# A change to a kernel

A Trainium2 kernel in raw Bass. Each change is traced through the code before it is run; then its result is given, and at the end why.

## The inputs

The reference program's inputs, by name, type and shape:

~~~text
x: float32 [3125, 160]
src: int32 [100000]
dst: int32 [100000]
edge_attr_3: float32 [100000, 3]
edge_attr_4: float32 [100000, 4]
edge_attr_64: float32 [100000, 64]
edge_attr_8: float32 [100000, 8]
node_vec1: float32 [3125, 1]
L0_gnn_Wsc0: float32 [64, 64]
L0_gnn_Wsc1: float32 [32, 32]
L0_gnn_Wl1_0: float32 [64, 64]
L0_gnn_Wl1_1: float32 [32, 32]
L0_gnn_Wfc1: float32 [8, 64]
L0_gnn_Wfc2: float32 [64, 64]
L0_gnn_Wfc3: float32 [64, 192]
L0_gnn_Wl2_s: float32 [96, 64]
L0_gnn_Wl2_v: float32 [96, 32]
L0_gnn_Wa: float32 [96, 1]
L1_gnn_W_skip0: float32 [64, 96]
L1_gnn_W_skip1: float32 [32, 32]
L1_gnn_W_nl0: float32 [64, 64]
L1_gnn_W_nl1: float32 [32, 32]
L1_gnn_W_fc1: float32 [64, 64]
L1_gnn_W_fc2: float32 [64, 224]
L1_gnn_W_out_s: float32 [96, 96]
L1_gnn_W_out_v: float32 [128, 32]
~~~

## The kernel

This version passes the check below. Parts that the changes do not touch are left out, as marked.

~~~python
from contextlib import ExitStack
import concourse.bass as bass
from concourse import mybir
from concourse.alu_op_type import AluOpType as ALU
F32 = mybir.dt.float32
I32 = mybir.dt.int32
ACT = mybir.ActivationFunctionType
AX = mybir.AxisListType
N, E = 3125, 100000
FT = 5
P = 128
NT = -(-N // P)
NP = NT * P
NC = NT // FT
assert NT % FT == 0
S, V = 64, 32
D = S + 3 * V
G = 4
NGRP = -(-E // (P * G))
NGRP += NGRP % 2
TILES = NGRP * G
EP = TILES * P
GE = G * P
WIN = 24
SWEEP = -(-(N + 1) // WIN)
ACCW = max(NP, N + WIN, SWEEP * WIN)
NTAB = 4
ZROWS = -(-(N + P) // (NGRP // 2))
TROWS = NGRP // 2 * ZROWS
OW = 96 + 96
GW = S + 5 * V
W8 = 8
FW = 288
LW = OW + 1
ROW_PARTS = (range(0, 4), range(4, 7))
ROOT_AT = 10
CHUNK = (0, 32, 160)
WF2_PARTS = ((0, 0, 160, 32), (0, 32, 0, 64), (1, 0, 64, 96), (1, 96, 192, 32),
             (2, 0, 128, 32), (2, 32, 192, 32), (2, 64, 128, 32), (2, 96, 192, 32))
RP = 112
RT = TILES // RP
assert RP * RT == TILES
NPAIR = TILES // 2
EPS = 1e-5
def since(eng, sem, count):
    if not isinstance(count, int) or count > 0:
        eng.wait_ge(sem, count)
def settled(eng, sem, count, passed):
    since(eng, sem, count)
    if not isinstance(count, int):
        eng.sem_inc(passed, 1)
def steps(eng, total, body, first, unroll):
    first = min(-(-first // unroll) * unroll, total)
    last = max(first, total // unroll * unroll)
    for s in range(first):
        body(s, s // unroll, s % unroll)
    if last > first:
        with eng.Fori(first // unroll, last // unroll) as j:
            for r in range(unroll):
                body(j * unroll + r, j, r)
    for s in range(last, total):
        body(s, s // unroll, s % unroll)
def lagged(s, j, r, lag, unroll):
    return s - lag, j + (r - lag) // unroll, (r - lag) % unroll
def runs(u, total):
    return not isinstance(u, int) or 0 <= u < total
def gnn_kernel(nc, t, out):
    top = ExitStack()
    with top:
        def sb(ctx, name, shape, dt=F32):
            return ctx.enter_context(nc.sbuf_tensor(name, shape, dt))
        def pb(ctx, name, shape, dt=F32):
            return ctx.enter_context(nc.psum_tensor(name, shape, dt))
        def sem(ctx, name):
            return ctx.enter_context(nc.semaphore(name))
# ... lines 76 to 88 left out
        a_col = sb(top, "a_col", [P, NT])
        a2_col = sb(top, "a2_col", [P, NT])
        win_ok = sb(top, "win_ok", [P, 1], I32)
        mv = sb(top, "mv", [P, NT, 2])
        rstd = sb(top, "rstd", [P, NT])
        ntmp = sb(top, "ntmp", [P, 2, NT])
        wf1 = sb(top, "wf1", [P, P])
        wf2 = sb(top, "wf2", [P, 3, P])
# ... lines 97 to 101 left out
        def rows(dram, tile):
            return dram[bass.ds(tile * P, P), :]
        def tile_rows(dram, m):
            return dram[m * FT * P:(m + 1) * FT * P, :].rearrange("(a p) f -> p a f", p=P)
# ... lines 106 to 109 left out
        with ExitStack() as c1:
# ... lines 111 to 142 left out
            def _(sp):
                sp.dma_start(src_i[:, :], t["src_col"]).then_inc(idx_in, 16)
                sp.dma_start(dst_i[:, :], t["dst_col"]).then_inc(idx_in, 16)
                sp.dma_start(base_i[:, :], t["dst_first"][0:1, :].to_broadcast([P, NGRP])).then_inc(idx_in, 16)
                sp.dma_start(tile_i[:, :], t["tile_first"][0:1, :].to_broadcast([P, TILES])).then_inc(tile_in, 16)
                for k in range(G):
                    sp.dma_start(slot_i[32 * k:32 * k + 32, :],
                                 t["slot_first"][k:k + 1, :].to_broadcast([32, NGRP])).then_inc(tile_in, 16)
                sp.wait_ge(wn_zero, 1)
                sp.dma_start(w_s[:, 0, :], t["L0_gnn_Wl1_0"]).then_inc(wn_in, 16)
                sp.dma_start(w_s[:, 1, :], t["L0_gnn_Wsc0"]).then_inc(wn_in, 16)
                for c in range(3):
                    for k, name in enumerate(("L0_gnn_Wl1_1", "L0_gnn_Wsc1")):
                        sp.dma_start(w_v[V * c:V * c + V, k, V * c:V * c + V], t[name]).then_inc(wn_in, 16)
                sp.dma_start(xres[:, :, :], t["x_rows"]).then_inc(x_in, 16)
                ea3_rows = t["ea3_rows"].rearrange("(p a) c e -> p a c e", a=RT)
                sh_rows = t["sh_rows"].rearrange("(p a) c e -> p a c e", a=RT)
                sp.wait_ge(consts, 1)
                for a in range(RT):
                    sp.dma_start(sh_rows[:, a, 0, :], ones[0:RP, :]).then_inc(ones_out, 16)
                for h, tiles in enumerate(ROW_PARTS):
                    since(sp, dirs_out, 16 * len(ROW_PARTS[0]) * h)
                    for a in tiles:
                        sp.dma_start(dirs[:, a - tiles[0], :, :], ea3_rows[:, a, :, :]).then_inc(dirs_in, 16)
                    sp.wait_ge(dirs_ready, h + 1)
                    for a in tiles:
                        sp.dma_start(sh_rows[:, a, 1:4, :], dirs[:, a - tiles[0], :, :]).then_inc(dirs_out, 16)
                sp.wait_ge(dirs_out, 16 * RT)
                sp.wait_ge(ones_out, 16 * RT)
            @block.gpsimd
            def _(pool):
                pool.memset(w_v[:, :, :], 0.0).then_inc(wn_zero, 1)
                pool.memset(ones[:, :], 1.0).then_inc(consts, 1)
                pool.memset(ident[:, :], 0.0).then_inc(consts, 1)
                pool.iota(lane_i[:, :], pattern=[[0, 1]], base=0, channel_multiplier=1).then_inc(lane_ok, 1)
                for k in range(2):
                    pool.iota(rank_i[:, k:k + 1], pattern=[[0, 1]], base=(191 + k) << 23,
                              channel_multiplier=-(1 << 23)).then_inc(lane_ok, 1)
                pool.wait_ge(consts, 2)
                pool.affine_select(out=ident[:, :], in_=ident[:, :], compare_op=ALU.not_equal, fill=1.0,
                                   base=0, pattern=[[-1, P]], channel_multiplier=1).then_inc(consts, 1)
                pool.memset(acc_a[:, :, :], 0.0).then_inc(zeroed, 1)
                pool.memset(acc_b[:, :, :], 0.0).then_inc(zeroed, 1)
                pool.memset(acc_c[:, :, :], 0.0).then_inc(zeroed, 1)
                pool.wait_ge(consts, 3)
                pool.wait_ge(zeroed, 3)
            @block.tensor
            def _(pe):
                pe.wait_ge(wn_scaled, 2)
                pe.wait_ge(xt_in, 32)
                for u in range(NT):
                    r = u % 2
                    since(pe, f_ready, u - 1)
                    since(pe, res_ready, u - 1)
                    parts = ps_n[r][:, 0:320].rearrange("p (k f) -> p k f", k=2)
                    here = slice(u * P, u * P + P)
                    pe.matmul(parts[:, :, 0:S], xt_s[:, here], w_s2[:, :, :], start=True, stop=True)
                    pe.matmul(parts[:, :, S:D], xt_v[:, here], w_v2[:, :, :], start=True, stop=True).then_inc(n_ready, 1)
                pe.wait_ge(ext_done, 1)
                pe.wait_ge(consts, 1)
                pe.matmul(ps_e[:, 0:1], ones[:, :], ext[:, 2:3], start=True, stop=True).then_inc(cnt_ps, 1)
            @block.scalar
            def _(act):
                act.dma_start(xt_s[:, :], t["xt"][0:S, :]).then_inc(xt_in, 16)
                act.dma_start(xt_v[:, :], t["xt"][S:D, :]).then_inc(xt_in, 16)
                act.dma_start(a_col[:, :], t["a_col"]).then_inc(a_in, 16)
                act.wait_ge(wn_in, 16 * 8)
                act.activation(w_s2[:, :, :], w_s[:, :, :], ACT.Copy, scale=1.0 / 8.0).then_inc(wn_scaled, 1)
                act.activation(w_v2[:, :, :], w_v[:, :, :], ACT.Copy, scale=float(V) ** -0.5).then_inc(wn_scaled, 1)
                act.wait_ge(a_in, 16)
                for u in range(NT):
                    m, at = divmod(u, FT)
                    if u in (ROOT_AT, ROOT_AT + 9):
                        h = int(u > ROOT_AT)
                        act.wait_ge(dsq_done, h + 1)
                        act.activation(dirn[:, 1, 0:len(ROW_PARTS[h]), :], dirn[:, 0, 0:len(ROW_PARTS[h]), :],
                                       ACT.Sqrt).then_inc(droot_done, 1)
                    act.wait_ge(n_ready, u + 1)
                    if at == 0 and m >= 2:
                        act.wait_ge(f_out[m % 2], 16 * (m // 2))
                    act.activation(frow[:, m % 2, at, :], ps_n[u % 2][:, 0:D], ACT.Copy,
                                   scale=a_col[:, u:u + 1]).then_inc(f_ready, 1)
                    if at == FT - 1:
                        act.wait_ge(f_ready, u + 1)
                        act.dma_start(tile_rows(t["f0"], m),
                                      frow[:, m % 2, :, :]).then_inc(f_out[m % 2], 16)
                act.wait_ge(f_out[0], 16 * (-(-NT // FT // 2)))
                act.wait_ge(f_out[1], 16 * (NT // FT // 2))
            @block.vector
            def _(dve):
                done = [0]
                def link(ins):
                    done[0] += 1
                    ins.then_inc(dv, 1)
                    dve.wait_ge(dv, done[0])
# ... lines 238 to 245 left out
                dve.wait_ge(a_in, 16)
                dve.tensor_tensor(a2_col[:, :], a_col[:, :], a_col[:, :], ALU.mult)
                link(dve.tensor_reduce(ext[:, 0:1], rel_f[:, :], AX.X, ALU.max))
                link(dve.tensor_reduce(ext[:, 1:2], rel_f[:, :], AX.X, ALU.min))
                link(dve.tensor_scalar(ext[:, 0:1], ext[:, 0:1], float(WIN), None, ALU.is_ge))
                link(dve.tensor_scalar(ext[:, 1:2], ext[:, 1:2], 0.0, None, ALU.is_lt))
                link(dve.tensor_tensor(ext[:, 2:3], ext[:, 0:1], ext[:, 1:2], ALU.add))
                dve.wait_ge(tile_in, 16 * (1 + G))
# ... lines 254 to 257 left out
                link(dve.tensor_reduce(ext[:, 4:5], tile_f[:, :], AX.X, ALU.min))
                link(dve.tensor_scalar(ext[:, 3:4], ext[:, 3:4], float(W8), None, ALU.is_ge))
                link(dve.tensor_scalar(ext[:, 4:5], ext[:, 4:5], 0.0, None, ALU.is_lt))
                link(dve.tensor_tensor(ext[:, 3:4], ext[:, 3:4], ext[:, 4:5], ALU.add))
                dve.tensor_tensor(ext[:, 2:3], ext[:, 2:3], ext[:, 3:4], ALU.add).then_inc(ext_done, 1)
                link(dve.tensor_scalar(lane_i[:, :], lane_i[:, :], 2, W8 - 1, ALU.logical_shift_right, ALU.bitwise_and))
                link(dve.tensor_copy(lane_f[:, :], lane_i[:, :]))
                link(dve.tensor_copy(slot_f[:, :], slot_i[:, :]))
                link(dve.tensor_scalar(slot_f[:, :], slot_f[:, :], lane_f[:, 0:1], None, ALU.add))
                def row_squares(h):
                    n = len(ROW_PARTS[h])
                    sq, tmp = dirn[:, 0, 0:n, :], dirn[:, 1, 0:n, :]
                    dve.wait_ge(dirs_in, 16 * ROW_PARTS[h][-1] + 16)
                    link(dve.tensor_tensor(sq, dirs[:, 0:n, 0, :], dirs[:, 0:n, 0, :], ALU.mult))
                    link(dve.tensor_tensor(tmp, dirs[:, 0:n, 1, :], dirs[:, 0:n, 1, :], ALU.mult))
                def row_sums(h):
                    n = len(ROW_PARTS[h])
                    sq, tmp = dirn[:, 0, 0:n, :], dirn[:, 1, 0:n, :]
                    link(dve.tensor_tensor(sq, sq, tmp, ALU.add))
                    link(dve.tensor_tensor(tmp, dirs[:, 0:n, 2, :], dirs[:, 0:n, 2, :], ALU.mult))
                    dve.tensor_tensor(sq, sq, tmp, ALU.add).then_inc(dsq_done, 1)
                def row_inverse(h):
                    n = len(ROW_PARTS[h])
                    dve.wait_ge(droot_done, h + 1)
                    link(dve.reciprocal(dirr[:, 0, 0:n, :], dirn[:, 1, 0:n, :]))
                    link(dve.tensor_tensor(dirr[:, 1, 0:n, :], dirr[:, 0, 0:n, :], dirr[:, 0, 0:n, :], ALU.mult))
                def row_newton(h):
                    n = len(ROW_PARTS[h])
                    inv, tmp = dirr[:, 0, 0:n, :], dirr[:, 1, 0:n, :]
                    link(dve.tensor_tensor(tmp, tmp, dirn[:, 0, 0:n, :], ALU.mult))
                    link(dve.tensor_scalar(tmp, tmp, -0.5 * 3.0 ** 0.5, 1.5 * 3.0 ** 0.5, ALU.mult, ALU.add))
                    link(dve.tensor_tensor(inv, inv, tmp, ALU.mult))
                def row_dirs(h):
                    n = len(ROW_PARTS[h])
                    dve.tensor_tensor(dirs[:, 0:n, :, :], dirs[:, 0:n, :, :],
                                      dirr[:, 0, 0:n, :].unsqueeze(2).to_broadcast([RP, n, 3, P]),
                                      ALU.mult).then_inc(dirs_ready, 1)
# ... lines 295 to 311 left out
                dve.wait_ge(cnt_ps, 1)
                link(dve.tensor_scalar(win_ok[:, :], ps_e[:, 0:1], 0.0, None, ALU.is_equal))
        with ExitStack() as cs:
            r_raw = sb(cacc, "r_raw", [P, 5, 96])
# ... lines 316 to 419 left out
            def _(sp):
# ... lines 421 to 426 left out
                def load_ea8(u, r):
                    since(sp, h1_ready, u - 1)
                    sp.dma_start(ea8[:, r, :], t["ea8"][:, bass.ds(u * 256, 256)]).then_inc(ea8_in[r], 16)
# ... lines 430 to 479 left out
                for u in range(NT):
# ... lines 481 to 484 left out
                    if at == FT - 1:
                        sp.dma_start(tile_rows(t["tabs"][0], m), skrow[:, m % 2, :, :]).then_inc(y_out[m % 2], 16)
                sp.wait_ge(y_out[0], 16 * (-(-NC // 2)))
                sp.wait_ge(y_out[1], 16 * (NC // 2))
                for r in range(3):
                    sp.wait_ge(feat_out[r], 16 * len(range(r, NT, 3)))
                sp.drain().then_inc(joined, 1)
                sp.wait_ge(joined, 5 * 2)
                def load_hot(g, r):
                    since(sp, hot4_done, g - 1)
                    sp.dma_start(dst_bc[:, r, :], t["hot_dst"][bass.ds(g, 1), :, :].squeeze(0)).then_inc(hot_in[r], 16)
                    sp.dma_start(dir_bc[:, r, :], t["hot_dir"][bass.ds(g, 1), :, :].squeeze(0)).then_inc(hot_in[r], 16)
                def load_window(g, r):
                    settled(sp, x_ready, g - 1, passed)
                    sp.dma_start(ea64[:, r, :], t["ea64"][bass.ds(g, 1), :, :].squeeze(0)).then_inc(ea_in[r], 16)
                    _, first = nc.values_load_multi_w_load_instructions(
                        tile_i[0:1, bass.ds(g * G, G)], engines=[mybir.EngineType.SP], min_val=0, max_val=N)
                    for k in range(G):
                        sp.dma_start(tabw[32 * k:32 * k + 32, r, :], t["feat"][bass.ds(first[k], W8), :]
                                     .rearrange("n (c f) -> (n c) f", c=4)).then_inc(tabw_in[r], 16)
                def load_src(g, r):
                    since(sp, same_done, g - 1)
                    sp.dma_start(src_bc[:, r, :, :].rearrange("p k e -> p (k e)"),
                                 t["src_rows"][bass.ds(g, 1), :].to_broadcast([P, GE])).then_inc(sb_in[r], 16)
                def load4(g, j, r):
                    if runs(g + 2, NGRP):
                        load_hot(g + 2, r)
                    if runs(g + 1, NGRP):
                        load_window(g + 1, 1 - r)
                    load_src(g, r)
# ... lines 515 to 519 left out
            def _(pool):
# ... lines 521 to 527 left out
                def gather(u, j, r):
                    if r % 4 == 0:
                        since(pool, gidx_done, j * 4 + r // 4 + 1)
                    since(pool, prod_done, u - 3)
                    if not isinstance(u, int):
                        pool.sem_inc(passed, 1)
                    for k in range(G):
                        at = r % 4 * G + k
                        pool.indirect_dma_start(
                            out=gat[:, r % 4, k, :], out_offset=None, in_=t["f0"],
                            in_offset=bass.IndirectOffsetOnAxis(ap=gidx[:, r // 4, at:at + 1], axis=0),
                        ).then_inc(gath[r % 4], 16)
# ... lines 540 to 550 left out
                for u in range(NT):
# ... lines 552 to 559 left out
                    for k in range(3):
# ... lines 561 to 563 left out
                        last = pool.tensor_scalar(fst[:, r, 1 + k, minus:minus + V], row[:, v_minus:v_minus + V],
                                                  -1.0, None, ALU.mult)
                    last.then_inc(stage_done, 1)
                pool.drain().then_inc(joined, 1)
# ... lines 568 to 570 left out
                def scatter(u, j, r):
                    into = [(r * 2 + k) % NTAB for k in range(2)]
                    for k in range(2):
                        since(pool, tab_in[into[k]], 16 * (j * 2 + r // 2))
                    settled(pool, sidx_done, u + 1, passed)
                    for k in range(2):
                        pool.indirect_dma_start(
                            out=t["tabs"][into[k]],
                            out_offset=bass.IndirectOffsetOnAxis(ap=sidx[:, r, k:k + 1], axis=0),
                            in_=summed[:, r, k, 0:OW], in_offset=None, compute_op=ALU.add,
                        ).then_inc(tab_in[into[k]], 16)
                steps(pool, NPAIR, scatter, 4, 4)
# ... lines 583 to 585 left out
            def _(act):
                act.wait_ge(w_in, 16 * 6)
                act.activation(w3[:, :], w3raw[:, :], ACT.Copy, scale=1.0 / 8.0).then_inc(w3_ok, 1)
                def gelus(u, j, r):
                    act.wait_ge(h1_ready, u + 1)
                    since(act, h2_ready, u - 1)
                    act.activation(h1[:, r % 2, :], ps_h1[:, :], ACT.Gelu_apprx_tanh,
                                   scale=8.0 ** -0.5).then_inc(g1_done, 1)
                    act.wait_ge(h2_ready, u + 1)
                    since(act, w_ready, u - 1)
                    act.activation(h2[:, r % 2, :], ps_h2[:, :], ACT.Gelu_apprx_tanh,
                                   scale=1.0 / 8.0).then_inc(g2_done, 1)
                    if r % 4 == 0 and runs(u + 4, NGRP):
                        since(act, prod_done, u - 8)
# ... lines 600 to 605 left out
                inv = 3072.0 ** -0.5
                act.activation(r_s[0:S, 0, :], r_raw[0:S, 0, 0:65], ACT.Copy, scale=inv).then_inc(r_ok, 1)
                act.activation(r_s[0:96, 1, :], r_raw[0:96, 1, 0:65], ACT.Copy, scale=inv * 3.0 ** -0.5).then_inc(r_ok, 1)
                for c in range(3):
                    act.activation(r_v[S:P, 1 + c, V * c:V * c + V], r_raw[S:P, 3, 0:V], ACT.Copy, scale=inv).then_inc(r_ok, 1)
                act.activation(r_v[0:96, 0, :], r_raw[0:96, 2, :], ACT.Copy, scale=inv).then_inc(r_ok, 1)
                act.wait_ge(r_ok, 6)
                act.drain().then_inc(joined, 1)
                act.wait_ge(joined, 5 * 1)
                def out_rows(u):
                    m, at = divmod(u, FT)
                    act.wait_ge(y_ready, u + 1)
                    if at == 0 and m >= 2:
                        act.wait_ge(y_out[m % 2], 16 * (m // 2))
                    act.activation(f1[:, u, 0:D], ps_y[u % 2][:, 0:D], ACT.Copy)
                    act.activation(skrow[:, m % 2, at, :], ps_y[u % 2][:, D:D + OW], ACT.Copy).then_inc(y_done, 1)
                for m in range(NC):
                    cols = slice(m * FT * P, (m + 1) * FT * P)
                    for c in range(1, 3):
                        q = slice(V * c, V * c + V)
                        act.activation(acc_c[q, 0, cols], acc_c[q, c, cols], ACT.Copy).then_inc(diag_done, 1)
                for m in range(NC):
                    if m == 1:
                        act.wait_ge(sq_done, 1)
                        act.activation(nrm[:, 1, :], nrm[:, 0, :], ACT.Sqrt).then_inc(root_done, 1)
                    tiles = slice(m * FT, (m + 1) * FT)
                    act.wait_ge(ln_var, m + 1)
                    act.activation(ntmp[:, 0, tiles], ntmp[:, 1, tiles], ACT.Sqrt).then_inc(ln_root, 1)
                    for u in range(m * FT, (m + 1) * FT):
                        act.wait_ge(tr_done, u + 1)
# ... lines 636 to 642 left out
                inv = 1.0 / 32.0
                act.activation(ro_s[0:V, :], ro_raw[0:V, 0, :], ACT.Copy, scale=inv * 3.0 ** -0.5).then_inc(ro_ok, 1)
                act.activation(ro_s[V:S, :], ro_raw[V:S, 0, :], ACT.Copy, scale=inv).then_inc(ro_ok, 1)
                act.activation(ro_s[S:P, :], ro_raw[S:P, 0, :], ACT.Copy, scale=inv).then_inc(ro_ok, 1)
                for k in range(2):
                    for q in range(4):
                        cross = q == 3 or (k == 1 and q == 1)
                        act.activation(ro_v[V * q:V * q + V, k, :], ro_raw[V * q:V * q + V, 1 + k, :], ACT.Copy,
                                       scale=inv * (2.0 ** -0.5 if cross else 1.0)).then_inc(ro_ok, 1)
                act.wait_ge(ro_ok, 11)
                act.drain().then_inc(joined, 1)
                act.wait_ge(joined, 5 * 2)
                def gathered(g, r):
                    act.wait_ge(x_ready, g + 1)
                    since(act, feat_done, 2 * (g - 1))
                    for i in range(2):
                        act.activation(xg[:, r, 2 * i:2 * i + 2, :], ps_x4[:, 2 * i:2 * i + 2, 0:3 * P], ACT.Copy)
                    act.activation(hid[:, r, :].rearrange("p (i e) -> p i e", i=2), ps_x4[:, 0:2, 3 * P:4 * P],
                                   ACT.Relu).then_inc(relu_done, 1)
# ... lines 662 to 679 left out
            def window_sums(pe, r, ready):
                for n, (lhs, hi, lo, up) in enumerate(((ta, P, 0, 4), (tb, 96, 0, 1), (tc, 96, 1, 4))):
                    for k in range(G):
                        last = pe.matmul(ps_g[r][0:hi, (n * 4 + lo) * WIN:(n * 4 + up) * WIN],
                                         lhs[:, r, k, :, :].rearrange("p a b -> p (a b)"),
                                         sel[:, r, k, lo:up, :].rearrange("p a b -> p (a b)"),
                                         start=k == 0, stop=k == G - 1)
                last.then_inc(ready, 1)
            @block.tensor
            def _(pe):
                pe.wait_ge(w_in, 16 * 6)
                pe.wait_ge(w3_ok, 1)
                def layer1(u, r, j):
                    pe.wait_ge(ea8_in[r], 16 * (j + 1))
                    since(pe, g1_done, u)
                    pe.matmul(ps_h1[:, :], w1[:, :], ea8[:, r, :], start=True, stop=True).then_inc(h1_ready, 1)
                def layer2(u, r):
                    pe.wait_ge(g1_done, u + 1)
                    since(pe, g2_done, u)
                    pe.matmul(ps_h2[:, :], w2[:, :], h1[:, r, :], start=True, stop=True).then_inc(h2_ready, 1)
                def layer3(u, r):
                    pe.wait_ge(g2_done, u + 1)
                    since(pe, prod_done, u - 1)
                    for k in range(G):
                        h = S * (k // 2)
                        last = pe.matmul(ps_w[r][:, k, 0:192], h2[h:h + S, r, P * (k % 2):P * (k % 2) + P],
                                         w3[h:h + S, :], start=True, stop=True)
                    last.then_inc(w_ready, 1)
# ... lines 708 to 723 left out
                def general():
                    def step(u, j, r):
                        layer1(u, r, j)
                        layer2(u, r)
                        layer3(u, r)
                        settled(pe, prod_done, u + 1, passed)
                        with pe.Fori(0, SWEEP) as n:
                            pe.wait_ge(sel_ready, u * SWEEP + n + 1)
                            window_sums(pe, r, agg_done)
                            settled(pe, acc_done, u * SWEEP + n + 1, passed)
                    steps(pe, NGRP, step, 4, 2)
                def nodes():
                    def update(u):
                        since(pe, xp_done, u - 2)
                        here = slice(u * P, u * P + P)
                        to_s, to_v = ps_r[u % 3][:, 0:65], ps_r[u % 3][:, 65:161]
                        pe.matmul(to_s, acc_a[:, 0, here], r_s[:, 0, :], start=True, stop=False)
                        pe.matmul(to_s, acc_c[:, 0, here], r_s[0:96, 1, :], start=False, stop=True)
                        pe.matmul(to_v, acc_b[:, 0, here], r_v[0:96, 0, :], start=True, stop=False)
                        for c in range(3):
                            last = pe.matmul(to_v, acc_a[:, 1 + c, here], r_v[:, 1 + c, :], start=False, stop=c == 2)
                        last.then_inc(r_ready, 1)
                    def turn(u):
                        pe.wait_ge(x1_done, u + 1)
                        since(pe, xt2_done, u - 1)
                        pe.transpose(ps_x[u % 2][0:S, 0, :], xres[:, u, 0:S], ident[:, :])
                        pe.transpose(ps_x[u % 2][0:96, 1, :], xres[:, u, S:D], ident[:, :]).then_inc(tr_done, 1)
                    def project(u):
                        r = u % 2
                        pe.wait_ge(xt2_done, u + 1)
                        since(pe, y_done, u - 1)
                        pe.matmul(ps_y[r][:, 0:S], xt2_s[:, r, :], wn_s[:, 0:S], start=True, stop=True)
                        pe.matmul(ps_y[r][:, D:D + 96], xt2_s[:, r, :], wn_s[:, S:160], start=True, stop=True)
                        pe.matmul(ps_y[r][:, S:D], xt2_v[:, r, :], wn_v[:, 0, :], start=True, stop=True)
                        pe.matmul(ps_y[r][:, D + 96:D + OW], xt2_v[:, r, :], wn_v[:, 1, :], start=True,
                                  stop=True).then_inc(y_ready, 1)
                    for m in range(NC + 1):
                        if m < NC:
                            pe.wait_ge(diag_done, 2 * (m + 1))
                            for u in range(m * FT, (m + 1) * FT):
# ... lines 764 to 773 left out
                    def front(g, r, turn):
                        pe.wait_ge(ea_in[r], 16 * (turn + 1))
                        since(pe, relu_done, g)
                        for i in range(2):
                            pe.matmul(ps_x4[:, i, 3 * P:4 * P], wf1[:, :], ea64[:, r, P * i:P * i + P], start=True, stop=True)
                        gather(g, r, turn)
# ... lines 780 to 815 left out
                def window_gather(g, r, turn):
                    pe.wait_ge(tabw_in[r], 16 * G * (turn + 1))
                    pe.wait_ge(hot4_done, g + 1)
                    for c in range(3):
                        for k in range(G):
                            rows_k = slice(32 * k, 32 * k + 32)
                            last = pe.matmul(ps_x4[:, k, P * c:P * c + P], tabw[rows_k, r, CHUNK[c]:CHUNK[c] + P], hot[rows_k, r, :], start=True, stop=True)
                    last.then_inc(x_ready, 1)
# ... lines 824 to 838 left out
                def join(k):
                    pe.drain().then_inc(joined, 1)
                    pe.wait_ge(joined, 5 * k)
# ... lines 842 to 855 left out
            def _(dve):
                dve.wait_ge(pos_ok, 1)
                dve.wait_ge(y_in, 16)
                def select(u, r, rel, hot_count):
                    since(dve, sel_ready, hot_count - 1)
                    dve.tensor_tensor(ohot[:, :, :], pos[:, :].unsqueeze(1).to_broadcast([P, G, WIN]),
                                      rel.unsqueeze(2).to_broadcast([P, G, WIN]), ALU.is_equal).then_inc(hot_done, 1)
                    dve.wait_ge(hot_done, hot_count)
                    dve.tensor_tensor(sel[:, r, :, :, :], ohot[:, :, :].unsqueeze(2).to_broadcast([P, G, 4, WIN]),
                                      y[:, bass.ds(u * G, G), :].unsqueeze(3).to_broadcast([P, G, 4, WIN]),
                                      ALU.mult).then_inc(sel_ready, 1)
                def products(u, j, r):
                    dve.wait_ge(w_ready, u + 1)
                    dve.wait_ge(gath[r], 16 * G * (j + 1))
                    h = r % 2
                    dve.tensor_tensor(ta[:, h, :, :, :], ps_w[h][:, :, 0:2 * S].rearrange("p k (a s) -> p k a s", a=2),
                                      gat[:, r, :, 0:S].unsqueeze(2).to_broadcast([P, G, 2, S]), ALU.mult)
                    gv = gat[:, r, :, S:D].rearrange("p k (c u) -> p k c u", c=3)
                    for dst, at in ((tb, 2 * S), (tc, 2 * S + V)):
                        last = dve.tensor_tensor(dst[:, h, :, :, :],
                                                 ps_w[h][:, :, at:at + V].unsqueeze(2).to_broadcast([P, G, 3, V]),
                                                 gv, ALU.mult)
                    last.then_inc(prod_done, 1)
                def add_window(r, base):
                    for acc, hi, at, n in ((acc_a, P, 0, 4), (acc_b, 96, 4 * WIN, 1), (acc_c, 96, 9 * WIN, 3)):
                        part = acc[:, :, bass.ds(base, WIN)]
                        last = dve.tensor_tensor(part, part,
                                                 ps_g[r][0:hi, at:at + n * WIN].rearrange("p (c w) -> p c w", c=n),
                                                 ALU.add)
                    last.then_inc(acc_done, 1)
                def fast():
                    def step(s, j, r):
                        if runs(s, NGRP):
                            since(dve, agg_done, s - 1)
                            select(s, r % 2, rel_f[:, bass.ds(s * G, G)], s + 1)
                            products(s, j, r)
                        u, _, ur = lagged(s, j, r, 2, 4)
                        if runs(u, NGRP):
                            base = dve.value_load(base_i[0:1, bass.ds(u, 1)], min_val=0, max_val=N)
                            dve.wait_ge(agg_done, u + 1)
                            since(dve, acc_done, u)
                            add_window(ur % 2, base)
                    split_steps(dve, NGRP, 2, step, 4)
                def general():
                    def step(u, j, r):
                        since(dve, acc_done, u * SWEEP)
                        products(u, j, r)
                        settled(dve, cur_done, u * (SWEEP + 1), passed)
                        dve.tensor_copy(dcur[:, :], dst_f[:, bass.ds(u * G, G)]).then_inc(cur_done, 1)
                        with dve.Fori(0, SWEEP) as n:
                            dve.wait_ge(cur_done, u * (SWEEP + 1) + n + 1)
                            select(u, r % 2, dcur[:, :], u * SWEEP + n + 1)
                            dve.wait_ge(agg_done, u * SWEEP + n + 1)
                            add_window(r % 2, n * WIN)
                            dve.tensor_scalar(dcur[:, :], dcur[:, :], float(-WIN), None, ALU.add).then_inc(cur_done, 1)
                    steps(dve, NGRP, step, 4, 4)
                def nodes():
                    done = [0]
                    def link(ins):
                        done[0] += 1
                        ins.then_inc(ch, 1)
                        dve.wait_ge(ch, done[0])
                    dve.wait_ge(pidx_ok, 1)
                    link(dve.tensor_scalar(pad_off[:, :], src_f[:, :], -1.0, pidx[:, :], ALU.mult, ALU.add))
                    def updated(u):
                        here, ps = xres[:, u, :], ps_r[u % 3]
                        dve.wait_ge(r_ready, u + 1)
                        dve.tensor_tensor(alpha[:, u:u + 1], ps[:, S:S + 1], a2_col[:, u:u + 1], ALU.mult).then_inc(al_done, 1)
                        dve.wait_ge(al_done, u + 1)
                        dve.scalar_tensor_tensor(here[:, 0:S], ps[:, 0:S], alpha[:, u:u + 1], here[:, 0:S],
                                                 ALU.mult, ALU.add)
                        dve.scalar_tensor_tensor(here[:, S:D], ps[:, 65:161], alpha[:, u:u + 1], here[:, S:D],
                                                 ALU.mult, ALU.add).then_inc(xp_done, 1)
                        dve.wait_ge(xp_done, u + 1)
                        dve.bn_stats(bst[:, u, :], here).then_inc(bs_done, 1)
                    def squares():
                        dve.wait_ge(attr_in, 16)
                        link(dve.tensor_tensor(nrm[:, 0, :], sh[:, :, 0], sh[:, :, 0], ALU.mult))
                        link(dve.tensor_tensor(nrm[:, 1, :], sh[:, :, 1], sh[:, :, 1], ALU.mult))
                        link(dve.tensor_tensor(nrm[:, 0, :], nrm[:, 0, :], nrm[:, 1, :], ALU.add))
                        link(dve.tensor_tensor(nrm[:, 1, :], sh[:, :, 2], sh[:, :, 2], ALU.mult))
                        dve.tensor_tensor(nrm[:, 0, :], nrm[:, 0, :], nrm[:, 1, :], ALU.add).then_inc(sq_done, 1)
                    def inverse():
                        dve.wait_ge(root_done, 1)
                        link(dve.reciprocal(rel_f[:, :], nrm[:, 1, :]))
                    def newton():
                        link(dve.tensor_tensor(nrm[:, 1, :], rel_f[:, :], rel_f[:, :], ALU.mult))
                        link(dve.tensor_tensor(nrm[:, 1, :], nrm[:, 1, :], nrm[:, 0, :], ALU.mult))
                        link(dve.tensor_scalar(nrm[:, 1, :], nrm[:, 1, :], -0.5 * 3.0 ** 0.5, 1.5 * 3.0 ** 0.5, ALU.mult, ALU.add))
                        link(dve.tensor_tensor(rel_f[:, :], rel_f[:, :], nrm[:, 1, :], ALU.mult))
                    def directions():
                        link(dve.tensor_tensor(sh[:, :, :], sh[:, :, :],
                                               rel_f[:, :].unsqueeze(2).to_broadcast([P, TILES, 3]), ALU.mult))
                    parts = (squares, inverse, newton, directions)
                    for m in range(NC):
                        chunk = range(m * FT, (m + 1) * FT)
                        for u in chunk:
                            updated(u)
                        for u in chunk:
                            dve.wait_ge(bs_done, u + 1)
                            dve.bn_aggr(mv[:, u, :], bst[:, u, :]).then_inc(mv_done, 1)
                        dve.wait_ge(mv_done, (m + 1) * FT)
                        layer_norm_scale(dve, link, mv, ntmp, rstd, ln_var, ln_root, slice(m * FT, (m + 1) * FT), m + 1)
                        for u in chunk:
                            dve.tensor_scalar(xres[:, u, :], xres[:, u, :], mv[:, u, 0:1], rstd[:, u:u + 1],
                                              ALU.subtract, ALU.mult).then_inc(x1_done, 1)
                        if m < len(parts):
                            parts[m]()
                def second_layer(sweep):
                    def window_hot(g, r, turn):
                        dve.wait_ge(hot_in[r], 32 * (turn + 1))
                        since(dve, x_ready, g - 1)
                        dve.scalar_tensor_tensor(hot[:, r, :], dst_bc[:, r, :], slot_f[:, bass.ds(g, 1)], dir_bc[:, r, :],
                                                 ALU.is_equal, ALU.mult).then_inc(hot4_done, 1)
                    def equal(g, r, turn):
                        dve.wait_ge(sb_in[r], 16 * (turn + 1))
                        since(dve, d_ready, 2 * (g - 1))
                        dve.tensor_tensor(same[:, r, :, :], src_bc[:, r, :, :],
                                          src_f[:, bass.ds(g * G, G)].unsqueeze(2).to_broadcast([P, G, P]),
                                          ALU.is_equal).then_inc(same_done, 1)
                    def products(u, j, r):
                        dve.wait_ge(w4_ready, u + 1)
                        dve.wait_ge(relu_done, j * 2 + r // 2 + 1)
                        since(dve, o_ready, u - 1)
                        dve.tensor_tensor(prod[:, r % 2, :, :, :].rearrange("p k c e -> p k (c e)"),
                                          ps_w4[:, :, 0:3 * P], xg[:, r // 2, r % 2 * 2:r % 2 * 2 + 2, :],
                                          ALU.mult).then_inc(feat_done, 1)
                    def finish(u, r):
                        dve.wait_ge(os_done, u + 1)
                        dve.tensor_tensor(ash[:, :, :, :], ps_o[:, :, 96:128].unsqueeze(2).to_broadcast([P, 2, 3, V]),
                                          sh[:, bass.ds(u * 2, 2), :].unsqueeze(3).to_broadcast([P, 2, 3, V]),
                                          ALU.mult).then_inc(ash_done, 1)
                        dve.wait_ge(ash_done, u + 1)
                        dve.tensor_tensor(msg[:, r % 2, :, 96:OW], ps_o[:, :, 128:224],
                                          ash[:, :, :, :].rearrange("p k c u -> p k (c u)"), ALU.add).then_inc(ov_done, 1)
                    def target(u, r):
                        two = bass.ds(u * 2, 2)
                        dve.wait_ge(sum_done, u + 1)
                        dve.scalar_tensor_tensor(moved[:, r % 2, :], summed[:, r, :, OW:LW].squeeze(2), rank2,
                                                 pad_off[:, two], ALU.is_gt, ALU.mult).then_inc(moved_done, 1)
                        dve.wait_ge(moved_done, u + 1)
                        dve.tensor_tensor(sidx[:, r, :], moved[:, r % 2, :], src_f[:, two], ALU.add).then_inc(sidx_done, 1)
                    def step(s, j, r):
                        if sweep and r % 2 == 0:
                            if runs(j * 2 + r // 2 + 1, NGRP):
                                sweep(j * 2 + r // 2 + 1)
                        if runs(s, NPAIR):
                            products(s, j, r)
                            if r % 2 == 0:
                                if runs(j * 2 + r // 2 + 2, NGRP):
                                    window_hot(j * 2 + r // 2 + 2, r // 2, j + 1)
                                equal(j * 2 + r // 2, r // 2, j)
                        u, _, ur = lagged(s, j, r, 1, 4)
                        if runs(u, NPAIR):
                            finish(u, ur)
                        u, _, ur = lagged(s, j, r, 3, 4)
                        if runs(u, NPAIR):
                            target(u, ur)
                    rank1, rank2 = rank_i[:, 0:1].bitcast(F32), rank_i[:, 1:2].bitcast(F32)
                    for r in range(2):
                        for k in range(2):
                            dve.tensor_copy(msg[:, r, k, OW:LW], rank1).then_inc(rank_set, 1)
                    dve.wait_ge(rank_set, 4)
                    window_hot(0, 0, 0)
                    window_hot(1, 1, 0)
                    if sweep:
                        dve.memset(gfeat[:, :, :], 0.0).then_inc(lane_set, 1)
                        dve.wait_ge(lane_ok4, 1)
                        dve.wait_ge(lane_set, 1)
                        sweep(0)
                    split_steps(dve, NPAIR, 3, step, 4, short=4)
                def sweep(g):
                    for k in range(G):
                        q = g * G + k
                        settled(dve, gfeat_done, q, passed)
                        dve.memset(gacc[:, :], 0.0)
                        dve.tensor_copy(gsh[:, :], sh[:, bass.ds(q, 1), :].squeeze(1))
                        dve.tensor_copy(gcur[:, :], dst_f[:, bass.ds(q, 1)]).then_inc(gcur_done, 1)
                        with dve.Fori(0, NT) as b:
                            settled(dve, gcur_done, q * (NT + 1) + b + 1, passed_g)
                            dve.tensor_scalar(goh[:, :], lane[:, :], gcur[:, 0:1], None, ALU.is_equal).then_inc(goh_done, 1)
                            settled(dve, gt_ready, q * NT + b + 1, passed_g)
                            dve.tensor_copy(goht[:, :], ps_x4[:, 2, 3 * P:4 * P]).then_inc(goht_done, 1)
                            settled(dve, gx_ready, q * NT + b + 1, passed_g)
                            dve.tensor_tensor(gacc[:, :], gacc[:, :], ps_x4[:, 3, 0:D], ALU.add)
                            dve.tensor_scalar(gcur[:, :], gcur[:, :], float(-P), None, ALU.add).then_inc(gcur_done, 1)
                        settled(dve, gcur_done, (q + 1) * (NT + 1), passed)
                        v = [gacc[:, S + V * c:S + V * c + V] for c in range(3)]
                        y = [gsh[:, c:c + 1] for c in range(3)]
                        at_v = (gfeat[:, 1, S:96], gfeat[:, 2, 0:32], gfeat[:, 2, S:96])
                        at_x = (gfeat[:, 1, 96:P], gfeat[:, 2, 32:S], gfeat[:, 2, 96:P])
                        dve.tensor_copy(gfeat[:, 0, V:96], gacc[:, 0:S])
                        dve.tensor_copy(gfeat[:, 1, 0:S], gacc[:, 0:S])
                        for c in range(3):
                            dve.tensor_copy(at_v[c], v[c])
                            dve.tensor_scalar(gtmp[:, c, :], v[(c + 2) % 3], y[(c + 1) % 3], None, ALU.mult)
                        dve.tensor_scalar(gtmp[:, 3, :], v[0], y[0], None, ALU.mult).then_inc(gstep, 1)
                        settled(dve, gstep, q * 2 + 1, passed)
                        for c in range(3):
                            dve.scalar_tensor_tensor(at_x[c], v[(c + 1) % 3], y[(c + 2) % 3], gtmp[:, c, :],
                                                     ALU.mult, ALU.subtract)
                        dve.scalar_tensor_tensor(gacc[:, 0:V], v[1], y[1], gtmp[:, 3, :], ALU.mult, ALU.add).then_inc(gstep, 1)
                        settled(dve, gstep, q * 2 + 2, passed)
                        dve.scalar_tensor_tensor(gfeat[:, 0, 0:V], v[2], y[2], gacc[:, 0:V],
                                                 ALU.mult, ALU.add).then_inc(gfeat_done, 1)
                def join(k):
                    dve.drain().then_inc(joined, 1)
                    dve.wait_ge(joined, 5 * k)
                ok = dve.value_load(win_ok[0:1, 0:1], min_val=0, max_val=1)
                with dve.If(ok):
                    fast()
                    join(1)
                    nodes()
                    join(2)
                    second_layer(None)
                with dve.Else():
                    general()
                    join(1)
                    nodes()
                    join(2)
                    second_layer(sweep)
        c4.close()
        with ExitStack() as c5:
            tabs = sb(c5, "tabs", [P, NC, NTAB, FT, OW])
            tsum = sb(c5, "tsum", [P, 2, 2, FT, OW])
            so = sb(c5, "so", [P, 2, FT, OW])
            sg = sb(c5, "sg", [P, 2, FT, 96])
            upd = sb(c5, "upd", [P, 2, FT, D])
            bst5 = sb(c5, "bst5", [P, NT, 6])
            orow = sb(c5, "orow", [P, NC, FT, D])
            tin = [sem(c5, f"tin{i}") for i in range(NC)]
            half_done, half2_done, so_done, sg_done, upd_done, res_done, bs5, mv5 = (
                sem(c5, n) for n in ("half_done", "half2_done", "so_done", "sg_done", "upd_done", "res_done", "bs5", "mv5"))
            lv5, lr5, on_done, ch5, o_out = sem(c5, "lv5"), sem(c5, "lr5"), sem(c5, "on_done"), sem(c5, "ch5"), sem(c5, "o_out")
            block = c5.enter_context(nc.Block())
            @block.sync
            def _(sp):
                for m in range(NC):
                    for k in range(2):
                        sp.dma_start(tabs[:, m, k, :, :], tile_rows(t["tabs"][k], m)).then_inc(tin[m], 16)
                for m in range(NC):
                    sp.wait_ge(on_done, m + 1)
                    sp.dma_start(tile_rows(out, m), orow[:, m, :, :]).then_inc(o_out, 16)
                sp.wait_ge(o_out, 16 * NC)
            @block.gpsimd
            def _(pool):
                for m in range(NC):
                    pool.wait_ge(tin[m], 16 * NTAB)
                    since(pool, so_done, m - 1)
                    pool.tensor_tensor(tsum[:, m % 2, 1, :, :], tabs[:, m, 2, :, :], tabs[:, m, 3, :, :],
                                       ALU.add).then_inc(half2_done, 1)
            @block.scalar
            def _(act):
                for m in range(NC):
                    for k in range(2, NTAB):
                        act.dma_start(tabs[:, m, k, :, :], tile_rows(t["tabs"][k], m)).then_inc(tin[m], 16)
                for m in range(NC):
                    act.wait_ge(so_done, m + 1)
                    since(act, upd_done, m - 1)
                    act.activation(sg[:, m % 2, :, :], so[:, m % 2, :, 0:96], ACT.Sigmoid).then_inc(sg_done, 1)
                act.wait_ge(lv5, 1)
                act.activation(ntmp[:, 0, :], ntmp[:, 1, :], ACT.Sqrt).then_inc(lr5, 1)
            @block.vector
            def _(dve):
                done = [0]
                def link(ins):
                    done[0] += 1
                    ins.then_inc(ch5, 1)
                    dve.wait_ge(ch5, done[0])
                def sums(m):
                    r = m % 2
                    dve.wait_ge(tin[m], 16 * NTAB)
                    dve.tensor_tensor(tsum[:, r, 0, :, :], tabs[:, m, 0, :, :], tabs[:, m, 1, :, :], ALU.add).then_inc(half_done, 1)
                    dve.wait_ge(half_done, m + 1)
                    dve.wait_ge(half2_done, m + 1)
                    dve.tensor_tensor(so[:, r, :, :], tsum[:, r, 0, :, :], tsum[:, r, 1, :, :], ALU.add).then_inc(so_done, 1)
                def update(m):
                    r = m % 2
                    dve.wait_ge(sg_done, m + 1)
                    dve.tensor_tensor(upd[:, r, :, 0:S], so[:, r, :, 0:S], sg[:, r, :, 0:S], ALU.mult)
                    dve.tensor_tensor(upd[:, r, :, S:D].rearrange("p a (c u) -> p a c u", c=3),
                                      so[:, r, :, 96:OW].rearrange("p a (c u) -> p a c u", c=3),
                                      sg[:, r, :, S:96].unsqueeze(2).to_broadcast([P, FT, 3, V]), ALU.mult).then_inc(upd_done, 1)
                    dve.wait_ge(upd_done, m + 1)
                    here = xres[:, m * FT:(m + 1) * FT, :]
                    dve.tensor_tensor(here, here, upd[:, r, :, :], ALU.add).then_inc(res_done, 1)
                    dve.wait_ge(res_done, m + 1)
                    for u in range(m * FT, (m + 1) * FT):
                        dve.bn_stats(bst5[:, u, :], xres[:, u, :]).then_inc(bs5, 1)
                    for u in range(m * FT, (m + 1) * FT):
                        dve.wait_ge(bs5, u + 1)
                        dve.bn_aggr(mv[:, u, :], bst5[:, u, :]).then_inc(mv5, 1)
                for m in range(NC + 1):
                    if m < NC:
                        sums(m)
                    if m:
                        update(m - 1)
                dve.wait_ge(mv5, NT)
                layer_norm_scale(dve, link, mv, ntmp, rstd, lv5, lr5, slice(0, NT), 1)
                for u in range(NT):
                    m, at = divmod(u, FT)
                    mean, scale = mv[:, u, 0:1], rstd[:, u:u + 1]
                    dve.tensor_scalar(orow[:, m, at, 0:S], xres[:, u, 0:S], mean, scale, ALU.subtract, ALU.mult)
                    last = dve.tensor_scalar(orow[:, m, at, S:D].rearrange("p (u c) -> p c u", c=3),
                                             xres[:, u, S:D].rearrange("p (c u) -> p c u", c=3), mean, scale,
                                             ALU.subtract, ALU.mult)
                    if at == FT - 1:
                        last.then_inc(on_done, 1)
def layer_norm_scale(dve, link, mv, ntmp, rstd, var_ready, root_ready, tiles, turn):
    root, var, scale = ntmp[:, 0, tiles], ntmp[:, 1, tiles], rstd[:, tiles]
    dve.tensor_scalar(var, mv[:, tiles, 1], EPS, None, ALU.add).then_inc(var_ready, 1)
    dve.wait_ge(root_ready, turn)
    link(dve.reciprocal(scale, root))
    link(dve.tensor_tensor(root, scale, scale, ALU.mult))
    link(dve.tensor_tensor(root, root, var, ALU.mult))
    link(dve.tensor_scalar(root, root, -0.5, 1.5, ALU.mult, ALU.add))
    link(dve.tensor_tensor(scale, scale, root, ALU.mult))
def split_steps(eng, units, lag, body, unroll=2, short=0):
    first = -(-(lag + 2) // unroll) * unroll
    last = max(first, (units - short) // unroll * unroll)
    for s in range(first):
        body(s, s // unroll, s % unroll)
    if last > first:
        with eng.Fori(first // unroll, last // unroll) as j:
            for r in range(unroll):
                body(j * unroll + r, j, r)
    for s in range(last, units + lag):
        body(s, s // unroll, s % unroll)
def kernel(**inputs):
    import numpy as np
    import concourse.bacc as bacc
    from concourse.bass_utils import run_bass_kernel_spmd
    nc = bacc.Bacc("TRN2", target_bir_lowering=False, num_devices=1)
    arr = {k: np.asarray(v) for k, v in inputs.items()}
    def pad(a, n, value):
        full = np.full((n,) + a.shape[1:], value, a.dtype)
        full[:a.shape[0]] = a
        return full
    def cols(a):
        return np.ascontiguousarray(a.reshape(-1, P, *a.shape[1:]).swapaxes(0, 1))
    x = pad(arr["x"], NP, 0)
    x = np.concatenate([x[:, :S], x[:, S:].reshape(NP, V, 3).transpose(0, 2, 1).reshape(NP, 3 * V)], 1)
    src, dst = pad(arr["src"], EP, N), pad(arr["dst"], EP, N)
    ea8, ea64 = pad(arr["edge_attr_8"], EP, 0), pad(arr["edge_attr_64"], EP, 0)
    data = {
        "x_rows": cols(x), "xt": np.ascontiguousarray(x.T),
        "a_col": cols(pad(arr["node_vec1"][:, 0], NP, 0)),
        "src_col": cols(src), "dst_col": cols(dst), "src_rows": src.reshape(NGRP, GE),
        "dst_rows": dst.reshape(NGRP, G, P), "tile_first": np.ascontiguousarray(dst[::P]).reshape(1, TILES),
        "slot_first": np.ascontiguousarray(dst[::P].reshape(NGRP, G).T),
        "ea3_rows": np.ascontiguousarray(pad(arr["edge_attr_3"], EP, 1).reshape(TILES, P, 3).transpose(0, 2, 1)),
        "dst_first": np.ascontiguousarray(dst[::GE]).reshape(1, NGRP),
        "ea3": cols(pad(arr["edge_attr_3"], EP, 1)), "ea4": cols(pad(arr["edge_attr_4"], EP, 0)),
        "ea8": np.ascontiguousarray(ea8.reshape(NGRP, 2, 256, 8).transpose(1, 3, 0, 2)).reshape(16, NGRP * 256),
        "ea64": np.ascontiguousarray(ea64.reshape(NGRP, 2, 2, P, 64).transpose(0, 2, 4, 1, 3)).reshape(NGRP, P, 256),
    }
    for name in arr:
        if name.startswith(("L0_gnn_W", "L1_gnn_W")):
            data[name] = arr[name]
    arrays, t = {}, {}
    for name, a in data.items():
        arrays["in_" + name] = np.ascontiguousarray(a)
        t[name] = nc.dram_tensor("in_" + name, a.shape, mybir.dt.from_np(a.dtype), kind="ExternalInput").ap()
    def scratch(name, shape):
        return nc.dram_tensor(name, shape, F32, kind="Internal").ap()
    t["f0"] = scratch("f0", (NP, D))
    t["feat"] = scratch("feat", (NP, 4 * FW))
    t["sh_rows"] = scratch("sh_rows", (TILES, 4, P))
    t["hot_dst"] = nc.dram_tensor("hot_dst", (NGRP, P, P), I32, kind="Internal").ap()
    t["hot_dir"] = scratch("hot_dir", (NGRP, P, P))
    t["tabs"] = [scratch(f"tab{i}", (TROWS, OW)) for i in range(NTAB)]
    out = nc.dram_tensor("out", (NP, D), F32, kind="ExternalOutput").ap()
    gnn_kernel(nc, t, out)
    r = run_bass_kernel_spmd(nc, [arrays], core_ids=[0])
    return r.results[0]["out"][:N]
~~~

## The check

Each version is built for the chip and then run in the instruction-level simulator with its race detector on. The run must end, and the outputs must be finite and agree with the reference within bounds. A version can fail by a data race, a semaphore race, a deadlock, NaN or inf, wrong values, a read of memory that it has not written, or a refusal by the build. The simulator fills memory that was never written with NaN and refuses most reads of bytes that still belong to an earlier tile. The race detector takes semaphore waits and drains, with what follows from them, as order. Queue order serves between TensorE's matmuls and transposes, except in the row-tile case below; on another engine it does not order a compute instruction's write after an earlier compute instruction's read, whatever the distance. It also counts as data races, when nothing orders them, two engines on one PSUM bank and 32-partition quadrant, reads included; two matmuls from different row tiles of one tiling mode into one bank and quadrant; and two Pool instructions in which different Q7 cores both read or both write the same 16 partitions, the cores being counted from each operand's start partition. A wait on an engine's compute instruction covers its earlier compute instructions. Most reads of SBUF or PSUM bytes last written under another tensor's name are refused, padding included.

## Change 1, to the kernel above

~~~diff
--- before.py
+++ after.py
@@ -1104,6 +1104,8 @@
                     since(pool, so_done, m - 1)
                     pool.tensor_tensor(tsum[:, m % 2, 1, :, :], tabs[:, m, 2, :, :], tabs[:, m, 3, :, :],
                                        ALU.add).then_inc(half2_done, 1)
+                pool.wait_ge(lv5, 1)
+                pool.tensor_scalar(ntmp[:, 0, :], ntmp[:, 1, :], 0.5, None, ALU.pow).then_inc(lr5, 1)
             @block.scalar
             def _(act):
                 for m in range(NC):
@@ -1114,7 +1116,7 @@
                     since(act, upd_done, m - 1)
                     act.activation(sg[:, m % 2, :, :], so[:, m % 2, :, 0:96], ACT.Sigmoid).then_inc(sg_done, 1)
                 act.wait_ge(lv5, 1)
-                act.activation(ntmp[:, 0, :], ntmp[:, 1, :], ACT.Sqrt).then_inc(lr5, 1)
+                act.activation(bst5[:, :, 0], ntmp[:, 1, :], ACT.Identity, scale=ntmp[:,1,0:1], bias=ntmp[:, 1, 1:2])
             @block.vector
             def _(dve):
                 done = [0]
~~~

### Trace

1. Hunk 1 alters the Pool block of c5. After its `m` loop it adds `pool.wait_ge(lv5, 1)` and a Pool `tensor_scalar` with `ALU.pow` 0.5, from `ntmp[:, 1, :]` to `ntmp[:, 0, :]`, incrementing `lr5` by 1. Hunk 2 alters the ScalarE block: the Sqrt that wrote `ntmp[:, 0, :]` and incremented `lr5` becomes an Identity that writes `bst5[:, :, 0]`, with scale `ntmp[:,1,0:1]` and bias `ntmp[:, 1, 1:2]`, and no increment.

2. Semaphore counts. `lv5` has one incrementer, `dve.tensor_scalar(var, ...).then_inc(var_ready, 1)`, run once since `layer_norm_scale` is called once here with `lv5`. Its waiters are Pool and ScalarE, both at 1. `lr5` used to go up by 1 from ScalarE. Now it goes up by 1 from Pool, and the waiter is `dve.wait_ge(root_ready, turn)` with turn 1. With a single producer and a single value, no other increment can meet that wait.

3. Can the new Pool wait close a cycle? NC is 25/5 = 5.
   - m=0: Pool waits `tin[0]` at 64, and `since(pool, so_done, -1)` emits nothing.
   - m=2: it waits `so_done` at 1. m=4: it waits `so_done` at 3.
   - After m=4 `half2_done` is 5, before the `lv5` wait is reached.

   VectorE reaches `lv5` after `sums(4)`, `update(4)` and `mv5` at 25. These need `half2_done` 5 and `sg_done` 5. ScalarE gives the fifth `sg_done` before its own `lv5` wait. Every prerequisite precedes the new waits, so all three engines move on.

4. Is the Pool instruction legal? Both operands are F32 `[P, NT]` = [128, 25] in SBUF, starting at partition 0, and no PSUM is touched. The form (immediate, None, one op) matches the file's `pool.tensor_scalar(..., -1.0, None, ALU.mult)`. The Trainium skill does not say whether Pool takes `pow`. Nothing printed refuses it, but it is a residual doubt.

5. Value of the Pool result. `var` holds variance + 1e-5, positive even for the padded rows of tile 24 (3125 to 3199). A power of 0.5 is the square root that Sqrt gave. The chain then takes the reciprocal and refines it with `-0.5, 1.5`, one Newton step, which shrinks a small error in the root. The output should stay within bounds.

6. Order on `ntmp[:, 0, :]`. Its earlier users are the block 2 ScalarE Sqrts and the VectorE chain.
   - Sqrt side: VectorE waited on `ln_root` for turns 1 to 5, so those writes are covered through VectorE.
   - VectorE side: its block 2 accesses went through `link`, and the `lv5` increment comes from a later VectorE instruction.

   Pool's wait on `lv5` therefore covers both. VectorE reads `root` only after `lr5`, which is attached to the Pool instruction itself. That is the completion signal described in the Trainium skill's GPSIMD page. The preceding Pool instruction writes `tsum`, so it shares no bytes with this one.

7. ScalarE's reads: does anything overwrite `ntmp[:, 1, :]` while Identity runs? After `lr5` VectorE writes `scale` (`rstd`), then `root` twice, then `scale`. `var` is only read, by `tensor_tensor(root, root, var, ALU.mult)`. Pool only reads row 1 as well. Columns 0 and 1 of that row, used for scale and bias, were written by the same `lv5` instruction, whose slice is (0, 25). All the sharing is read against read.

8. ScalarE's write: `bst5[:, :, 0]` is [128, 25] with a step of 6, matching the input shape. Does it clobber statistics still needed? The readers are `dve.bn_aggr(mv[:, u, :], bst5[:, u, :]).then_inc(mv5, 1)`, 25 of them (u=0, 12 and 24 alike). `dve.wait_ge(mv5, NT)` stands before the `lv5` instruction, so every read has finished before ScalarE passes its wait. The `bn_stats` writes were waited for through `bs5` up to 25. The later code reads `mv`, `rstd` and `xres`, never `bst5`.

9. Is Identity with pointer operands allowed? ACTIVATE computes func(scale·in + bias) with [P,1] pointers for either, per the Trainium skill's ScalarE page, which also lists identity as filler in every table set. The value is var0·var + var1: finite, and read by nobody. The missing `then_inc` strands no waiter, since the only `lr5` wait is now met by Pool. No later access to `bst5` needs ordering against this write.

10. Weighing. No buffer is added, so space is unchanged. The riskiest new access is the ScalarE write over `bst5`, closed by `dve.wait_ge(mv5, NT)` ahead of the `lv5` increment. The Pool write into `ntmp[:, 0, :]` is closed by `pool.wait_ge(lv5, 1)` and the wait on `lr5`. The remaining uncertainty is whether the builder accepts `pow` on Pool. The forecast is a pass.

Verdict before the run: it passes the check (chance of passing: 86 in 100).

### Result

The version was refused by the build.

~~~text
AssertionError: tensor_scalar on nc.gpsimd: op0=pow and op1=bypass must each be one of bypass, add, subtract, mult, max, min, is_equal, is_gt, is_ge, is_le, is_lt, the Pool engine's TENSOR_SCALAR op set (neuron-cc: NCC_IXCG966 "Instruction engine check failed (Pool)"; a bit-vector op pair is a Vector-engine-only form there, NCC_IBIR766). not_equal and the bit-vector ops run on nc.vector.tensor_scalar; divide, pow, mod and abs_max on neither engine's tensor_scalar
  line 1230, in kernel: gnn_kernel(nc, t, out)
  line 1100, in gnn_kernel: @block.gpsimd
  line 1108, in _: pool.tensor_scalar(ntmp[:, 0, :], ntmp[:, 1, :], 0.5, None, ALU.pow).then_inc(lr5, 1)
~~~

## Why change 1 failed

Another version passed the same check. Against the failing version:

~~~diff
--- before.py
+++ after.py
@@ -1104,8 +1104,10 @@
                     since(pool, so_done, m - 1)
                     pool.tensor_tensor(tsum[:, m % 2, 1, :, :], tabs[:, m, 2, :, :], tabs[:, m, 3, :, :],
                                        ALU.add).then_inc(half2_done, 1)
+                pool.memset(a2_col[:, :], 0.5).then_inc(half2_done, 1)
                 pool.wait_ge(lv5, 1)
-                pool.tensor_scalar(ntmp[:, 0, :], ntmp[:, 1, :], 0.5, None, ALU.pow).then_inc(lr5, 1)
+                pool.wait_ge(half2_done, NC+1)
+                pool.tensor_tensor(ntmp[:, 0, :], ntmp[:, 1, :], a2_col[:, :], ALU.pow).then_inc(lr5, 1)
             @block.scalar
             def _(act):
                 for m in range(NC):
@@ -1116,7 +1118,7 @@
                     since(act, upd_done, m - 1)
                     act.activation(sg[:, m % 2, :, :], so[:, m % 2, :, 0:96], ACT.Sigmoid).then_inc(sg_done, 1)
                 act.wait_ge(lv5, 1)
-                act.activation(bst5[:, :, 0], ntmp[:, 1, :], ACT.Identity, scale=ntmp[:,1,0:1], bias=ntmp[:, 1, 1:2])
+                act.activation(tsum[:, 0, 0, 0, 0:25], ntmp[:, 1, :], ACT.Identity, scale=ntmp[:,1,0:1], bias=ntmp[:, 1, 1:2])
             @block.vector
             def _(dve):
                 done = [0]
~~~

The build stops at `pool.tensor_scalar(ntmp[:, 0, :], ntmp[:, 1, :], 0.5, None, ALU.pow)`. The rule comes from the message: on Pool both ops of a `tensor_scalar` must belong to a fixed set of bypass, add, subtract, mult, max, min and five comparisons (is_equal, is_gt, is_ge, is_le, is_lt). Here op0 is `pow` and op1, from `None`, is bypass. Bypass is in the set and `pow` is not. The message adds that `pow` runs on neither Pool's nor VectorE's `tensor_scalar`. The operands' shape, dtype and memory play no part, and no semaphore or data order is reached.

The repair replaces the immediate exponent with a tensor. `pool.memset(a2_col[:, :], 0.5)` fills a [P, NT] buffer whose last printed readers are the `updated` calls of the earlier block. `pool.wait_ge(half2_done, NC+1)` waits for 6, that is five sums plus the memset. Then `pool.tensor_tensor(..., a2_col[:, :], ALU.pow)` raises each variance to 0.5 and increments `lr5`. The passing run shows that this build accepts `pow` in that form. It computes the same root by an accepted instruction, so it removes the cause and does not hide it.

On a chip. The build refuses this version, so no program exists and nothing reaches a chip.

The trace in hindsight. Step 4 went wrong. It said the form "matches the file's `pool.tensor_scalar(..., -1.0, None, ALU.mult)`" and that "Nothing printed refuses it". The match covers the immediate and the absent second op, but the opcode differs: `mult` is in Pool's set, and `pow` is not. Legality was carried from one opcode to another.

The step did name the deciding question, whether Pool takes `pow`, and step 10 kept it as the remaining uncertainty, yet the forecast gave it little weight. The printed kernel holds no `ALU.pow` at all: its roots are ScalarE `ACT.Sqrt` calls, and its Pool arithmetic printed above uses only `mult` and `ALU.add`. That absence gave no support for the new op, though the op set itself appears only in the message.

Steps 2, 3, 6 and 8, on counts and ordering, hold on a recount against the printed lines. Step 7 miscounts: after `lr5` VectorE writes `root` three times, not twice (two `tensor_tensor` and one `tensor_scalar`). Its conclusion stands, since none of these writes touches `ntmp[:, 1, :]`. The trace named no second fault.

To carry over. When an edit moves a computation to another engine with a new ALU op, check that very op for that engine and that instruction form; a neighbour with the same form and a different op proves nothing about it.
